# A change to a kernel

A Trainium2 kernel in Tile for eight cores. Each change is traced through the code before it is run; then its result is given, and at the end why.

## The inputs

From the reference program:

~~~python
kernel_name = 'mk_conv_seq_d1_conv_nhwc768_1b4fcf'
_drawn_inputs = setup_float32
def setup_float32(seed: int = 0):
    np.random.seed(seed)
    _w = jnp.asarray
    def _rec_inputs():
        import jax
        import jax.numpy as jnp
        _gk = jax.random.key(0)
        x = -4.65e-05 + 0.9999 * jax.random.normal(jax.random.fold_in(_gk, 1), (4, 128, 128, 768), jnp.float32)
        return x
    x = _rec_inputs()
    def _L0_conv_setup():
        import jax, jax.numpy as jnp
        import numpy as np
        HIDDEN = 768
        NUM_BLOCKS = 8
        BLOCK = HIDDEN // NUM_BLOCKS
        FACTOR = 1
        LAMBDA = 0.01
        SCALE = 0.02
        def _softshrink(v, lam):
            return jnp.sign(v) * jnp.maximum(jnp.abs(v) - lam, 0.0)
        key = jax.random.key(0)
        k0, k1, k2, k3, k4 = jax.random.split(key, 5)
        B, H, W, C = (4, 128, 128, HIDDEN)
        x = jax.random.normal(k0, (B, H, W, C), dtype=jnp.float32)
        w1 = SCALE * jax.random.normal(k1, (2, NUM_BLOCKS, BLOCK, BLOCK * FACTOR), dtype=jnp.float32)
        b1 = SCALE * jax.random.normal(k2, (2, NUM_BLOCKS, BLOCK * FACTOR), dtype=jnp.float32)
        w2 = SCALE * jax.random.normal(k3, (2, NUM_BLOCKS, BLOCK * FACTOR, BLOCK), dtype=jnp.float32)
        b2 = SCALE * jax.random.normal(k4, (2, NUM_BLOCKS, BLOCK), dtype=jnp.float32)
        return {'x': x, 'w1': w1, 'b1': b1, 'w2': w2, 'b2': b2}
    _L0_conv_all = _L0_conv_setup()
    _L0_conv_in = {k: v for k, v in _L0_conv_all.items() if k in ('w1', 'b1', 'w2', 'b2', )}
    del _L0_conv_all
    return {
        "x": x,
        "L0_conv_w1": _L0_conv_in["w1"],
        "L0_conv_b1": _L0_conv_in["b1"],
        "L0_conv_w2": _L0_conv_in["w2"],
        "L0_conv_b2": _L0_conv_in["b2"],
    }
def setup_float32(seed=0):
    import zlib
    import numpy as np
    out = dict(_drawn_inputs(seed))
    spreads = {}
    factors = {'L0_conv_b1': 8.0}
    for name, (base, spread) in spreads.items():
        noise = np.random.default_rng([zlib.crc32(name.encode()), seed]).standard_normal(out[name].shape)
        drawn = base * np.exp(spread * noise) if base else spread * noise
        out[name] = jnp.asarray(drawn.astype(out[name].dtype))
    for name, factor in factors.items():
        out[name] = (out[name] * factor).astype(out[name].dtype)
    return out
def setup_inputs():
    return {k: jnp.asarray(v).astype(jnp.bfloat16) for k, v in setup_float32(0).items()}
~~~

## The kernel

This version passes the check below.

~~~python
import numpy as np
import ml_dtypes
import concourse.bass as bass
from concourse import mybir
from concourse.replica_groups import get_cc_xor_peer_info
BF = mybir.dt.bfloat16
F32 = mybir.dt.float32
ALU = mybir.AluOpType
ACTF = mybir.ActivationFunctionType
POOL = mybir.EngineType.Pool
SP = mybir.EngineType.SP
PE = mybir.EngineType.PE
ACT = mybir.EngineType.Activation
DVE = mybir.EngineType.DVE
N = 128
C = 96
CH = 768
LAM = 0.01
NB = 4
def input_shard_spec():
    blk = ("core_a", "core_b", "hbm")
    return {
        "x": (None, None, None, blk),
        "L0_conv_w1": (None, blk, None, None),
        "L0_conv_b1": (None, blk, None),
        "L0_conv_w2": (None, blk, None, None),
        "L0_conv_b2": (None, blk, None),
    }
def _tables():
    th = 2 * np.pi / N
    s = 1 / np.sqrt(N)
    k = np.arange(N)
    kw = np.arange(65)
    ho = np.arange(1, 64)
    a = th * np.outer(k, kw)
    fwe = np.stack([np.cos(a), -np.sin(a)], -1).reshape(N, 130) * s
    fwo = np.stack([-np.sin(a), -np.cos(a)], -1).reshape(N, 130) * s
    rc = np.concatenate([np.cos(th * np.outer(kw, k)), np.sin(th * np.outer(ho, k))], 0) * s
    rc[0] *= 0.5
    rc[64] *= 0.5
    r5 = np.concatenate([np.cos(th * np.outer(k, kw)), np.sin(th * np.outer(k, ho))], 1) * s
    a2 = th * np.outer(np.arange(64), k)
    sg = (-1.0) ** k
    fe = np.stack([2 * np.cos(a2), -2 * np.sin(a2)], 1) * s
    fo = np.stack([2 * np.sin(a2), 2 * np.cos(a2)], 1) * s
    fe[0, 0], fe[0, 1] = s, sg * s
    fo[0, 0], fo[0, 1] = -sg * s, s
    eye = np.eye(N)
    flip = eye[(-k) % N]
    parts = {
        "fwe": fwe, "fwo": fwo, "rc": rc, "r5": r5,
        "fe": fe.reshape(N, N), "fo": fo.reshape(N, N),
        "me": (eye + flip) / 2, "md": (eye - flip) / 2, "mdn": -(eye - flip) / 2,
        "ih": eye / 2, "ihn": -eye / 2,
    }
    offs, o = {}, 0
    for n, v in parts.items():
        offs[n] = (o, o + v.shape[1])
        o += v.shape[1]
    return np.concatenate(list(parts.values()), 1).astype(ml_dtypes.bfloat16), offs
def kernel(tc, ins, outs):
    nc = tc.nc
    x, out = ins["x"], outs[0]
    tab, offs = _tables()
    xw = x.rearrange("b h w c -> b w h c")
    ow = out.rearrange("b h w c -> b w h c")
    with (
        tc.sbuf_pool(name="const", bufs=1) as cpool,
        tc.sbuf_pool(name="big", bufs=1) as big,
        tc.sbuf_pool(name="raw", bufs=2) as rawp,
        tc.sbuf_pool(name="gs", bufs=4) as gsp,
        tc.sbuf_pool(name="sh", bufs=3) as shp,
        tc.sbuf_pool(name="qs", bufs=2) as qsp,
        tc.psum_pool(name="ps", bufs=8) as pp,
    ):
        ct = cpool.tile([N, tab.shape[1]], BF, name="ct")
        hi = np.float32(ml_dtypes.bfloat16(-LAM))
        lamt = np.repeat([[hi], [-LAM - hi]], 192, 1).astype(ml_dtypes.bfloat16)
        T = {n: ct[:, a:b] for n, (a, b) in offs.items()}
        wm = cpool.tile([C + 1, 2, 192], BF, name="wm")
        w4r = cpool.tile([C + 3, 192], BF, name="w4r")
        w4i = cpool.tile([C, 192], BF, name="w4i")
        xfs = [big.tile([N, N, C], BF, name=f"xf{i}") for i in range(2)]
        a1 = big.tile([C + 1, N, 130], BF, name="a1")
        nc.vector.memset(a1[C:C + 1], 0.0)
        nc.vector.memset(a1[C:C + 1, 0:1, :], 1.0)
        osp = big.tile([N, N, C], BF, name="osp")
        eo = big.tile([N, C, N], BF, name="eo")
        spec = big.tile([N, 384], BF, name="spec")
        o1s = [big.tile([C + 3, 2, 2, N], BF, name=f"o1_{i}") for i in range(4)]
        for t in o1s:
            nc.vector.memset(t[C:C + 3], 1.0)
        stages = [big.tile([N, 8, CH], BF, name=f"stage{i}") for i in range(NB)]
        busy = {"A": 0.0, "V": 0.0}
        def evac(dst, src, n):
            if busy["A"] + n / 1.2 + 52 <= busy["V"] + n / 0.96 + 65:
                busy["A"] += n / 1.2 + 52
                nc.scalar.copy(dst, src)
            else:
                busy["V"] += n / 0.96 + 65
                nc.vector.tensor_copy(dst, src)
        raws = {}
        def fetch(u, q):
            lo, hi = 16 * q + 1, 112 - 16 * q
            n = 15 if q == 3 else 16
            if u == 0:
                if q == 0:
                    nc.sync.dma_start(out=osp[:, 0:1, :], in_=xw[u, :, 0:1, :])
                nc.sync.dma_start(out=osp[:, lo:lo + 16, :], in_=xw[u, :, lo:lo + 16, :])
                nc.scalar.dma_start(out=osp[:, 129 - lo - n:129 - lo, :], in_=xw[u, :, 129 - lo - n:129 - lo, :])
                raws[u, q] = osp[:, lo:lo + 16, :], osp[:, 128 - lo:112 - lo:-1, :], osp[:, 0:1, :]
            else:
                rt = rawp.tile([N, 33, C], BF, name="rt")
                nc.scalar.dma_start(out=rt[:, 0:16, :], in_=xw[u, :, lo:lo + 16, :])
                nc.scalar.dma_start(out=rt[:, 16:32, :], in_=xw[u, :, hi:hi + 16, :])
                if q == 3:
                    nc.scalar.dma_start(out=rt[:, 32:33, :], in_=xw[u, :, 0:1, :])
                raws[u, q] = rt[:, 0:16, :], rt[:, 31:15:-1, :], rt[:, 32:33, :]
        def fold(u, q):
            xf = xfs[u % 2]
            lo = 16 * q + 1
            n = 15 if q == 3 else 16
            ra, rv, r0 = raws.pop((u, q))
            nc.vector.tensor_add(xf[:, lo:lo + 16, :], ra, rv)
            (nc.gpsimd if u else nc.vector).tensor_sub(xf[:, 64 + lo:64 + lo + n, :], ra[:, 0:n], rv[:, 0:n])
            if q == 3:
                nc.gpsimd.tensor_add(xf[:, 0:1, :], r0, r0)
        def s1(u, q):
            xf = xfs[u % 2]
            lo = 16 * q + 1
            ev = list(range(lo, lo + 16)) + ([0] if q == 3 else [])
            od = list(range(64 + lo, 64 + lo + (15 if q == 3 else 16)))
            groups = []
            for lst in (ev, od):
                groups += [lst[g:g + 3] for g in range(0, 15, 3)] + [[r] for r in lst[15:]]
            for g in groups:
                ps = pp.tile([N, 512], F32, name="ps")
                for i, r in enumerate(g):
                    fw = T["fwe"] if r < 65 else T["fwo"]
                    nc.tensor.matmul(ps[0:C, i * 130:(i + 1) * 130], lhsT=xf[:, r, :], rhs=fw, start=True, stop=True)
                m = len(g)
                evac(a1[0:C, g[0]:g[0] + m, :], ps[0:C, 0:m * 130].rearrange("p (a b) -> p a b", a=m), m * 130)
                yield 67 * m
        def mix(kws, gs):
            m = len(kws)
            ps = pp.tile([N, 512], F32, name="ps")
            for i, kw in enumerate(kws):
                o = ps[:, i * 192:(i + 1) * 192]
                nc.tensor.matmul(o, lhsT=a1[:, :, 2 * kw], rhs=wm[:, 0, :], start=True, stop=False)
                nc.tensor.matmul(o, lhsT=a1[0:C, :, 2 * kw + 1], rhs=wm[0:C, 1, :], start=False, stop=True)
            evac(gs[:, 0:m * 192], ps[:, 0:m * 192], m * 192)
        def hdft(m, gs, o1):
            ps = pp.tile([N, 512], F32, name="ps")
            for ri in range(2):
                for i in range(m):
                    nc.tensor.matmul(ps[0:C, (ri * m + i) * N:(ri * m + i + 1) * N],
                                     lhsT=gs[:, i * 192 + ri * C:i * 192 + (ri + 1) * C], rhs=T["rc"],
                                     start=True, stop=True)
            busy["A"] += m * 213 + 52
            nc.scalar.activation(o1[0:C, :, 0:m, :], ps[0:C, 0:2 * m * N].rearrange("p (r a b) -> p r a b", r=2, a=m),
                                 ACTF.Relu)
        def mlp(m, o1):
            ps = pp.tile([N, 512], F32, name="ps")
            for i in range(m):
                o = ps[:, i * 192:(i + 1) * 192]
                nc.tensor.matmul(o, lhsT=o1[:, 0, i, :], rhs=w4r[:], start=True, stop=False)
                nc.tensor.matmul(o, lhsT=o1[0:C, 1, i, :], rhs=w4i[:], start=False, stop=True)
            sh = shp.tile([N, 384], BF, name="sh")
            busy["A"] += m * 160 + 52
            nc.scalar.activation(sh[:, 0:m * 192], ps[:, 0:m * 192], ACTF.Relu)
            return ps, sh
        def shrink(m, dst, ps, sh):
            busy["V"] += m * 200 + 65
            nc.vector.scalar_tensor_tensor(dst, ps[:, 0:m * 192], 2 * LAM, sh[:, 0:m * 192], op0=ALU.add, op1=ALU.min)
        def loop(u):
            todo = [(0, 64)] + [(k, k + 1) for k in range(1, 63, 2)] + [(63,)]
            n = len(todo)
            of = osp[:].rearrange("p s c -> p (s c)")
            gst, o1t, vt = {}, {}, {}
            for i in range(n + 5):
                if 0 <= i - 5:
                    kws = todo[i - 5]
                    dst = spec[:] if i == 5 else of[:, 2 * kws[0] * C:2 * (kws[0] + len(kws)) * C]
                    shrink(len(kws), dst, *vt.pop(i - 5))
                    if i == 5:
                        special()
                if i < n:
                    gst[i] = gsp.tile([N, 384], BF, name="gs")
                    mix(todo[i], gst[i])
                if 0 <= i - 2 < n:
                    o1t[i - 2] = o1s[(u * n + i) % 4]
                    hdft(len(todo[i - 2]), gst.pop(i - 2), o1t[i - 2])
                if 0 <= i - 4 < n:
                    vt[i - 4] = mlp(len(todo[i - 4]), o1t.pop(i - 4))
                yield 1050 if 4 <= i < n else 700
        def special():
            ps = pp.tile([N, 512], F32, name="ps")
            r0, i0, r6, i6 = (spec[:, j * C:(j + 1) * C] for j in range(4))
            nc.tensor.matmul(ps[:, 0:C], lhsT=T["me"], rhs=r0, start=True, stop=False)
            nc.tensor.matmul(ps[:, 0:C], lhsT=T["mdn"], rhs=i6, start=False, stop=True)
            nc.tensor.matmul(ps[:, C:2 * C], lhsT=T["md"], rhs=i0, start=True, stop=False)
            nc.tensor.matmul(ps[:, C:2 * C], lhsT=T["me"], rhs=r6, start=False, stop=True)
            evac(osp[:, 0:2, :], ps[:, 0:2 * C].rearrange("p (a b) -> p a b", a=2), 192)
        def s5(u):
            for g in range(0, C, 4):
                ps = pp.tile([N, 512], F32, name="ps")
                for i in range(4):
                    nc.tensor.matmul(ps[:, i * N:(i + 1) * N], lhsT=osp[:, :, g + i], rhs=T["r5"], start=True, stop=True)
                evac(eo[:, g:g + 4, :], ps[:].rearrange("p (a b) -> p a b", a=4), 512)
                yield
        def s6(u, j):
            xf = xfs[u % 2]
            st = stages[(u * 16 + j) % NB]
            last = j == 15
            h0 = 4 * j + 1
            nq = 3 if last else 4
            eoh = eo[:].rearrange("p c s -> p s c")
            def half(fm, im, col, row, n):
                ps = pp.tile([N, 512], F32, name="ps")
                nc.tensor.matmul(ps[:, 0:n * C], lhsT=T[fm], rhs=eoh[:, col:col + n, :], start=True, stop=False)
                nc.tensor.matmul(ps[:, 0:n * C], lhsT=T[im], rhs=xf[:, row:row + n, :], start=False, stop=True)
                return ps
            P = half("fe", "ih", h0, h0, 4)
            Q = half("fo", "ihn", 64 + h0, 64 + h0, nq)
            busy["A"] += 372
            busy["V"] += 930
            pv = P[:, 0:4 * C].rearrange("p (a b) -> p a b", a=4)
            qs = qsp.tile([N, 4, C], F32, name="qs")
            nc.scalar.copy(qs[:, 0:nq, :], Q[:, 0:nq * C].rearrange("p (a b) -> p a b", a=nq))
            qv = qs[:, 0:nq, :]
            nc.vector.tensor_sub(st[:, 0:nq, 0:C], pv[:, 0:nq], qv)
            if last:
                nc.scalar.copy(st[:, 3:4, 0:C], pv[:, 3:4])
                nc.vector.tensor_add(st[:, 6:3:-1, 0:C], pv[:, 0:nq], qv)
                Z = half("fe", "ih", 0, 0, 1)
                nc.scalar.copy(st[:, 7:8, 0:C], Z[:, 0:C].unsqueeze(1))
            else:
                nc.vector.tensor_add(st[:, 7:3:-1, 0:C], pv, qv)
        with tc.collective(replica_groups=[list(range(8))], shared_outs=[s[:] for s in stages], sems=2 * NB) as cc:
            arr, crd = cc.sems[:NB], cc.sems[NB:]
            stores = {}
            def send(u, j):
                i = u * 16 + j
                b = i % NB
                st = stages[b]
                h0 = 4 * j + 1
                for arm in tc.SwitchCoreId([POOL, SP], n=128):
                    r = arm.logical % 8
                    if r:
                        p = get_cc_xor_peer_info(arm.logical, r)
                        if i >= NB:
                            cc.wait_inc(crd[b], 1, block_collective=True)
                        cc.remote_dma_fused([bass.RemoteDMATransfer(
                            dma_engine_mask=p.peer_dma_mask,
                            pieces=[([st[:, q, 0:C]],
                                     [bass.Dst(st[:, q, r * C:(r + 1) * C], rid=p.peer_routing_id, pnc=p.peer_pid,
                                               write_sem=arr[b].sem)]) for q in range(8)])])
                    else:
                        cc.wait_entry_barrier(synchronizes=[st[:]])
                        tot = sum(bin(get_cc_xor_peer_info(arm.logical + q, q).peer_dma_mask).count("1")
                                  for q in range(1, 8))
                        cc.wait_inc(arr[b], tot, acquire=[st[:]])
                        if j == 15:
                            stores.setdefault((i, arm.logical), []).append(nc.sync.dma_start(out=ow[u, :, 61:68, :], in_=st[:, 0:7, :]))
                            stores.setdefault((i, arm.logical), []).append(nc.sync.dma_start(out=ow[u, :, 0:1, :], in_=st[:, 7:8, :]))
                        else:
                            stores.setdefault((i, arm.logical), []).append(nc.sync.dma_start(out=ow[u, :, h0:h0 + 4, :], in_=st[:, 0:4, :]))
                            stores.setdefault((i, arm.logical), []).append(nc.sync.dma_start(out=ow[u, :, 125 - h0:129 - h0, :], in_=st[:, 4:8, :]))
            def credit(i):
                if i < 0 or i + NB >= 64:
                    return
                b = i % NB
                for arm in tc.SwitchCoreId([POOL], n=128):
                    if arm.logical % 8 == 0:
                        ps = [get_cc_xor_peer_info(arm.logical, q) for q in range(1, 8)]
                        used, ts = 0, []
                        for p in sorted(ps, key=lambda p: bin(p.peer_dma_mask).count("1")):
                            m = p.peer_dma_mask & ~used
                            m &= -m
                            used |= m
                            ts.append(bass.RemoteDMATransfer(dma_engine_mask=m, dsts=[bass.Dst(
                                None, rid=p.peer_routing_id, pnc=p.peer_pid, write_sem=crd[b].sem)]))
                        sig = cc.remote_dma_fused(ts)
                        for d in stores[i, arm.logical]:
                            tc.add_manual_dep(sig.ins, d.ins.name, mybir.DependencyInfo(
                                mybir.DependencyClass.Sync, mybir.DependencyReason.DATA), reason="stage chunk stored")
            def main():
                for q in range(4):
                    fetch(0, q)
                for q in range(4):
                    fold(0, q)
                    run(s1(0, q))
                for k, _ in enumerate(loop(0)):
                    if k in (2, 3, 14, 20):
                        fetch(1, (2, 3, 14, 20).index(k))
                    if k in (12, 18, 24, 30):
                        fold(1, (12, 18, 24, 30).index(k))
                run(s5(0))
                for u in range(4):
                    total, done = (0, 0) if u == 3 else (128 * 67 + 33 * 1050 + 4 * 700, 0)
                    def nxt(u=u):
                        if u < 3:
                            for q in range(4):
                                yield from s1(u + 1, q)
                            yield from loop(u + 1)
                    g = nxt()
                    for j in range(16):
                        s6(u, j)
                        send(u, j)
                        credit(u * 16 + j - 2)
                        if u < 2 and j in (1, 2, 8, 12):
                            fetch(u + 2, (1, 2, 8, 12).index(j))
                        while done < total * j / 15:
                            d = next(g, None)
                            if d is None:
                                break
                            done += d
                        if u < 2 and j % 4 == 3:
                            fold(u + 2, j // 4)
                    for _ in g:
                        pass
                    if u < 3:
                        run(s5(u + 1))
            def run(g):
                for _ in g:
                    pass
            nc.scalar.dma_start(out=ct[:], in_=nc.inline_tensor(tab, name="dft_tables")[:, :])
            w1, w2 = ins["L0_conv_w1"], ins["L0_conv_w2"]
            b1, b2 = ins["L0_conv_b1"], ins["L0_conv_b2"]
            for p in range(2):
                nc.gpsimd.dma_start(out=wm[0:C, 0, p * C:(p + 1) * C], in_=w1[p, 0])
                nc.gpsimd.dma_start(out=wm[C:C + 1, 0, p * C:(p + 1) * C], in_=b1[p])
                nc.gpsimd.dma_start(out=w4r[0:C, p * C:(p + 1) * C], in_=w2[p, 0])
                nc.gpsimd.dma_start(out=w4r[C:C + 1, p * C:(p + 1) * C], in_=b2[p])
            nc.gpsimd.tensor_copy(wm[0:C, 1, C:], wm[0:C, 0, 0:C])
            nc.gpsimd.tensor_scalar_mul(wm[0:C, 1, 0:C], wm[0:C, 0, C:], -1.0)
            nc.gpsimd.tensor_copy(w4i[:, C:], w4r[0:C, 0:C])
            nc.gpsimd.tensor_scalar_mul(w4i[:, 0:C], w4r[0:C, C:], -1.0)
            nc.gpsimd.tensor_scalar_mul(wm[C:C + 1, 0, :], wm[C:C + 1, 0, :], 2 * N ** 0.5)
            nc.gpsimd.dma_start(out=w4r[C + 1:C + 3, :], in_=nc.inline_tensor(lamt, name="lam_rows")[:, :])
            with tc.manual_schedule(engines={PE, ACT, DVE}):
                main()
~~~

## The check

Each version is built for the chip and then run in the instruction-level simulator with its race detector on. The run must end, and the outputs must be finite and agree with the reference within bounds. A version can fail by a data race, a semaphore race, a deadlock, NaN or inf, wrong values, a read of memory that it has not written, or a refusal by the build. The simulator fills memory that was never written with NaN and refuses most reads of bytes that still belong to an earlier tile. Tile gives a tile its slot at its first write; tiles of one tag take their slots in the order in which the code first writes them, while other ready work may be reordered; a deadlock over slots is found when the kernel is built.

## Change 1, to the kernel above

~~~diff
--- before.py
+++ after.py
@@ -67,7 +67,7 @@
     with (
         tc.sbuf_pool(name="const", bufs=1) as cpool,
         tc.sbuf_pool(name="big", bufs=1) as big,
-        tc.sbuf_pool(name="raw", bufs=2) as rawp,
+        tc.sbuf_pool(name="raw", bufs=4) as rawp,
         tc.sbuf_pool(name="gs", bufs=4) as gsp,
         tc.sbuf_pool(name="sh", bufs=3) as shp,
         tc.sbuf_pool(name="qs", bufs=2) as qsp,
@@ -76,20 +76,21 @@
         ct = cpool.tile([N, tab.shape[1]], BF, name="ct")
         hi = np.float32(ml_dtypes.bfloat16(-LAM))
         lamt = np.repeat([[hi], [-LAM - hi]], 192, 1).astype(ml_dtypes.bfloat16)
+        ind = np.zeros((1, N, 130), ml_dtypes.bfloat16)
+        ind[0, 0] = 1
         T = {n: ct[:, a:b] for n, (a, b) in offs.items()}
         wm = cpool.tile([C + 1, 2, 192], BF, name="wm")
         w4r = cpool.tile([C + 3, 192], BF, name="w4r")
         w4i = cpool.tile([C, 192], BF, name="w4i")
         xfs = [big.tile([N, N, C], BF, name=f"xf{i}") for i in range(2)]
         a1 = big.tile([C + 1, N, 130], BF, name="a1")
-        nc.vector.memset(a1[C:C + 1], 0.0)
-        nc.vector.memset(a1[C:C + 1, 0:1, :], 1.0)
+        nc.gpsimd.dma_start(out=a1[C:C + 1], in_=nc.inline_tensor(ind, name="row0_mask")[:, :, :])
         osp = big.tile([N, N, C], BF, name="osp")
         eo = big.tile([N, C, N], BF, name="eo")
         spec = big.tile([N, 384], BF, name="spec")
         o1s = [big.tile([C + 3, 2, 2, N], BF, name=f"o1_{i}") for i in range(4)]
         for t in o1s:
-            nc.vector.memset(t[C:C + 3], 1.0)
+            nc.gpsimd.memset(t[C:C + 3], 1.0)
         stages = [big.tile([N, 8, CH], BF, name=f"stage{i}") for i in range(NB)]
         busy = {"A": 0.0, "V": 0.0}
         def evac(dst, src, n):
@@ -101,38 +102,39 @@
                 nc.vector.tensor_copy(dst, src)
         raws = {}
         def fetch(u, q):
-            lo, hi = 16 * q + 1, 112 - 16 * q
-            n = 15 if q == 3 else 16
+            lo = 8 * q + 1
+            n = 7 if q == 7 else 8
             if u == 0:
-                if q == 0:
+                if q == 7:
                     nc.sync.dma_start(out=osp[:, 0:1, :], in_=xw[u, :, 0:1, :])
-                nc.sync.dma_start(out=osp[:, lo:lo + 16, :], in_=xw[u, :, lo:lo + 16, :])
+                nc.sync.dma_start(out=osp[:, lo:lo + 8, :], in_=xw[u, :, lo:lo + 8, :])
                 nc.scalar.dma_start(out=osp[:, 129 - lo - n:129 - lo, :], in_=xw[u, :, 129 - lo - n:129 - lo, :])
-                raws[u, q] = osp[:, lo:lo + 16, :], osp[:, 128 - lo:112 - lo:-1, :], osp[:, 0:1, :]
+                raws[u, q] = osp[:, lo:lo + 8, :], osp[:, 128 - lo:120 - lo:-1, :], osp[:, 0:1, :]
             else:
-                rt = rawp.tile([N, 33, C], BF, name="rt")
-                nc.scalar.dma_start(out=rt[:, 0:16, :], in_=xw[u, :, lo:lo + 16, :])
-                nc.scalar.dma_start(out=rt[:, 16:32, :], in_=xw[u, :, hi:hi + 16, :])
-                if q == 3:
-                    nc.scalar.dma_start(out=rt[:, 32:33, :], in_=xw[u, :, 0:1, :])
-                raws[u, q] = rt[:, 0:16, :], rt[:, 31:15:-1, :], rt[:, 32:33, :]
+                rt = rawp.tile([N, 17, C], BF, name="rt")
+                nc.scalar.dma_start(out=rt[:, 0:8, :], in_=xw[u, :, lo:lo + 8, :])
+                nc.scalar.dma_start(out=rt[:, 8:16, :], in_=xw[u, :, 121 - lo:129 - lo, :])
+                if q == 7:
+                    nc.scalar.dma_start(out=rt[:, 16:17, :], in_=xw[u, :, 0:1, :])
+                raws[u, q] = rt[:, 0:8, :], rt[:, 15:7:-1, :], rt[:, 16:17, :]
         def fold(u, q):
             xf = xfs[u % 2]
-            lo = 16 * q + 1
-            n = 15 if q == 3 else 16
+            lo = 8 * q + 1
+            n = 7 if q == 7 else 8
             ra, rv, r0 = raws.pop((u, q))
-            nc.vector.tensor_add(xf[:, lo:lo + 16, :], ra, rv)
+            (nc.gpsimd if u == 1 else nc.vector).tensor_add(xf[:, lo:lo + 8, :], ra, rv)
             (nc.gpsimd if u else nc.vector).tensor_sub(xf[:, 64 + lo:64 + lo + n, :], ra[:, 0:n], rv[:, 0:n])
-            if q == 3:
+            if q == 7:
                 nc.gpsimd.tensor_add(xf[:, 0:1, :], r0, r0)
         def s1(u, q):
             xf = xfs[u % 2]
-            lo = 16 * q + 1
-            ev = list(range(lo, lo + 16)) + ([0] if q == 3 else [])
-            od = list(range(64 + lo, 64 + lo + (15 if q == 3 else 16)))
-            groups = []
-            for lst in (ev, od):
-                groups += [lst[g:g + 3] for g in range(0, 15, 3)] + [[r] for r in lst[15:]]
+            lo = 8 * q + 1
+            ev = list(range(lo, lo + 8)) + ([0] if q == 7 else [])
+            od = list(range(64 + lo, 64 + lo + (7 if q == 7 else 8)))
+            groups = [lst[g:g + 3] for lst in (ev, od) for g in (0, 3, 6)]
+            if q < 7:
+                groups[2].append(None)
+            groups = [[r for r in g if r is not None] for g in groups]
             for g in groups:
                 ps = pp.tile([N, 512], F32, name="ps")
                 for i, r in enumerate(g):
@@ -182,8 +184,8 @@
                     kws = todo[i - 5]
                     dst = spec[:] if i == 5 else of[:, 2 * kws[0] * C:2 * (kws[0] + len(kws)) * C]
                     shrink(len(kws), dst, *vt.pop(i - 5))
-                    if i == 5:
-                        special()
+                if i == 8:
+                    special()
                 if i < n:
                     gst[i] = gsp.tile([N, 384], BF, name="gs")
                     mix(todo[i], gst[i])
@@ -285,22 +287,24 @@
                             tc.add_manual_dep(sig.ins, d.ins.name, mybir.DependencyInfo(
                                 mybir.DependencyClass.Sync, mybir.DependencyReason.DATA), reason="stage chunk stored")
             def main():
-                for q in range(4):
+                for q in range(8):
                     fetch(0, q)
-                for q in range(4):
+                for q in range(8):
                     fold(0, q)
                     run(s1(0, q))
+                at = (2, 3, 4, 5, 12, 16, 20, 24)
                 for k, _ in enumerate(loop(0)):
-                    if k in (2, 3, 14, 20):
-                        fetch(1, (2, 3, 14, 20).index(k))
-                    if k in (12, 18, 24, 30):
-                        fold(1, (12, 18, 24, 30).index(k))
+                    for q in range(8):
+                        if k == at[q]:
+                            fetch(1, q)
+                        if k == at[q] + 7:
+                            fold(1, q)
                 run(s5(0))
                 for u in range(4):
                     total, done = (0, 0) if u == 3 else (128 * 67 + 33 * 1050 + 4 * 700, 0)
                     def nxt(u=u):
                         if u < 3:
-                            for q in range(4):
+                            for q in range(8):
                                 yield from s1(u + 1, q)
                             yield from loop(u + 1)
                     g = nxt()
@@ -308,15 +312,15 @@
                         s6(u, j)
                         send(u, j)
                         credit(u * 16 + j - 2)
-                        if u < 2 and j in (1, 2, 8, 12):
-                            fetch(u + 2, (1, 2, 8, 12).index(j))
+                        if u < 2 and j % 2 == 0:
+                            fetch(u + 2, j // 2)
                         while done < total * j / 15:
                             d = next(g, None)
                             if d is None:
                                 break
                             done += d
-                        if u < 2 and j % 4 == 3:
-                            fold(u + 2, j // 4)
+                        if u < 2 and j % 2 == 1:
+                            fold(u + 2, j // 2)
                     for _ in g:
                         pass
                     if u < 3:
~~~

### Trace

1. Hunks in order.
 - `rawp` goes from `bufs=2` to 4.
 - A host array `ind` is added. A gpsimd DMA of it replaces the two vector memsets of row `a1[C:C+1]`. The memset of the `o1s` rows moves to gpsimd.
 - `fetch` uses eight chunks of 8 columns, with `rt` as `[N, 17, C]`.
 - `fold` uses eight chunks, and its add runs on gpsimd for `u == 1`.
 - `s1` forms its groups in a new way.
 - `special()` moves from loop trip 5 to trip 8.
 - `main` gets eight-way fetch and fold schedules, both in `loop(0)` and in the sends loop.

2. Space, in bytes per partition.
 - ct has 260 + 4·128 + 5·128 = 1412 columns, 2824 B. wm is 768, w4r 384, w4i 384, which makes 4360.
 - xf is 49152, a1 33280, osp 24576, eo 24576, spec 768, o1s 4096, stages 49152. Running total 189960.
 - gs is 3072, sh 2304, qs 3072. Running total 198408.
 - rt is 4·17·96·2 = 13056, against 12672 before. Total 211464.
 - The Trainium skill's SBUF page gives about 208 KiB usable, 212992 B. About 1.5 KB remains and growth is 384 B, so the sum fits.

3. The mask row. `ind` has shape (1, 128, 130), is zero everywhere, and `ind[0, 0] = 1` sets all 130 columns of row 0. That equals the old pair of memsets. The DMA writes partition 96 of a1 with matching dtype and shape. Its reader is `lhsT=a1[:, :, 2 * kw]`, for which Tile derives the wait. This DMA covers only partition 96; partitions 0 to 95 of a1 depend on `s1` alone.

4. `nc.gpsimd.memset(t[C:C + 3], 1.0)` writes SBUF partitions 96 to 98. The operand is not in PSUM, so it is legal. Its later readers are the `mlp` matmuls, ordered through the tile. Closed.

5. Fetch for u = 0.
 - q=0: lo=1, low columns 1..8, high slice 120:128, reversed view 127:119:-1.
 - q=3: lo=25, low 25..32, high 96:104.
 - q=7: lo=57, n=7, low 57..64, high 65:72, reversed view 71:63:-1, which is 71 down to 64.
 - Column 0 arrives at q=7, and all fetches come before the folds. Columns 0..127 are all covered and each w is paired with 128−w. Closed by `osp[:, 128 - lo:120 - lo:-1, :]`.

6. Fetch for u ≥ 1. At q=0 `rt[:, 8:16]` holds columns 120..127, and `rt[:, 15:7:-1]` yields 127..120. At q=7 the source slice is 64:72 and slot 16 holds column 0. Slot 16 is read only under `if q == 7`. Every read byte has been written.

7. Fold. Targets are 8q+1..8q+8 and 65+8q upward. q=7 writes 57..64 and 121..127, plus row 0 from `r0`. All 128 rows of xf are written, row 0 included. The gpsimd operands are SBUF tiles. Closed.

8. Can four rt slots deadlock?
 - In `loop(0)`, q 0..3 are fetched at k=2..5 and folded at 9..12. q=4 is fetched at k=12; in the inner `for q` the fold of q=3 falls in the same trip, and three slots were already folded.
 - q=5 at 16 and later come after further folds (q=4 at 19), so at most four are live.
 - In the sends loop, fetch is at even j and fold at odd j, so one or two are live. Closed.

9. Does a fold for u+2 overwrite xf rows that `s6` still needs? `s6(u, j)` reads rows 4j+1..4j+4 and 65+4j upward. Fold q runs after j = 2q+1 and writes 8q+1..8q+8, exactly the rows just consumed. Row 0 is read by Z at j=15, before fold q=7 in program order, and Tile tracks the WAR. Closed.

10. `special()` at i=8. `spec` is written at i=5 by `shrink`, and the following shrinks write osp from row 2 upward. Rows 0 and 1 are needed only by `s5`, after the loop. With n=33 the range is 38 trips, so i=8 occurs. Closed.

11. The groups in `s1`.
 - For q=0, `ev` is 1..8, giving [1,2,3], [4,5,6], [7,8]. `None` is appended to `groups[2]` and then filtered out, so it has no effect. `od` is 65..72 with the same split.
 - A middle trip, q=4, gives 33..40 and 97..104, all consecutive.
 - For q=7, `ev` is `list(range(57, 65)) + [0]`, nine entries. The slices at 0, 3, 6 give [57,58,59], [60,61,62] and [63,64,0]. `od` is 121..127, giving 3, 3, 1.

12. Does the group [63,64,0] land where its rows belong? The evacuation is `evac(a1[0:C, g[0]:g[0] + m, :], ...)`, with g[0]=63 and m=3, so it writes rows 63, 64 and 65. The third PSUM block, from `xf[:, 0, :]`, goes to a1 row 65 instead of row 0. In the old code `[[r] for r in lst[15:]]` made [64] and [0] separate groups, so row 0 was evacuated alone. Nothing in the new lines splits the zero off.

13. Consequences.
 - Row 65 was written at q=0 by the odd group [65,66,67] and is overwritten at q=7, so the odd data for w=1 is lost.
 - Does anything else write `a1[0:C, 0, :]`? The only writers of a1 are the mask DMA, on partition 96, and this `evac`, whose starting rows run from 1 upward. So partitions 0..95 of row 0 are never written in any batch.

14. The first reader is `mix` in `loop(0)`, trip 0, kws=(0, 64): `lhsT=a1[:, :, 2 * kw]` spans all 128 rows, row 0 included, on partitions 0..96. These 96 partitions at row 0 are unwritten, so the matmul takes memory no instruction filled. a1 is the only tile of its tag and its pool is open from the start, so no earlier tile's data is there and the simulator's fill is NaN. Such an operand would also carry NaN into PSUM for output row 0.

15. Ranking. The unwritten row 0 is certain on every schedule and on the first `mix`, before any send. The clobbered row 65 would give wrong values, but it is met with or after that read. The symptom might be reported as NaN, yet the cause is a read of memory never written. No race, slot cycle or space fault was found elsewhere. The forecast is a failure at the first `mix`, as an uninitialised read.

Verdict before the run: it reads memory that it has not written, or goes out of bounds (chance of passing: 3 in 100).

### Result

The version read memory that it had not written, or went out of bounds.

~~~text
concourse.bass_interp.WorkerFailure: Worker process crashed during simulation: 1 (exit code 1), 2 (exit code 1), 3 (exit code 1), 4 (exit code 1), 5 (exit code 1), 6 (exit code 1), 7 (exit code 1), 8 (exit code 1)
Worker 1 raised RuntimeError: Attempt to read data for sbuf tensor a1_121 (id: 12) accessed memory that's partially uninitialized
(The other workers' errors are in this exception's `raised`, and on stderr.)
~~~

## Trying a fix

Steps 12 to 14 found it: the partially uninitialized tensor `a1_121` that worker 1 reports is `a1`, whose row 0 on partitions 0 to 95 stays unwritten because the group [63, 64, 0] evacuates to rows 63 to 65. Row 0 needs a group of its own.

~~~diff
--- before.py
+++ after.py
@@ -130,10 +130,9 @@
             xf = xfs[u % 2]
             lo = 8 * q + 1
-            ev = list(range(lo, lo + 8)) + ([0] if q == 7 else [])
+            ev = list(range(lo, lo + 8))
             od = list(range(64 + lo, 64 + lo + (7 if q == 7 else 8)))
             groups = [lst[g:g + 3] for lst in (ev, od) for g in (0, 3, 6)]
-            if q < 7:
-                groups[2].append(None)
-            groups = [[r for r in g if r is not None] for g in groups]
+            if q == 7:
+                groups.append([0])
             for g in groups:
                 ps = pp.tile([N, 512], F32, name="ps")
~~~

Every group is now a consecutive run, and at q=7 the list ends with [0], so `a1` rows 0 to 127 are each written once per batch and row 65 keeps its odd data. That trip has seven groups instead of six, which adds one short-lived `ps` tile. SBUF is unchanged. Values after the first `mix` were never reached, so a hidden fault in the new fold or fetch schedule remains possible, but the recounted columns and slots fit. Chance of passing: 91 in 100.

The patched version passed the check.

The run confirms the cause and the patch: the first `mix` no longer reads unwritten bytes, and the outputs agree within bounds. The patched version was not run on a chip. The patch cures the fault and gives up no part of the change, which keeps its eight chunks and four `rt` slots. It costs one more `ps` tile and one more evacuation per batch.

## Why change 1 failed

The rule is the check's own: a plain matmul's read of memory that the version has not written is refused. It met this code because `evac(a1[0:C, g[0]:g[0] + m, :], ...)` takes its rows from the group's first entry and length, so every group must be a consecutive run. Before the change, `[[r] for r in lst[15:]]` kept `[64]` and `[0]` as separate groups. A chip would be harmed too: the code leaves row 0 undefined on partitions 0 to 95 and row 65 wrong, giving wrong results (not run).

The trace in hindsight. The forecast was right. Steps 11 to 14 decided it.

Step 8 is false in two details, though its bound of four slots holds. The fetch of q=5 at k=16 comes before the fold of q=4 at k=19, not after it, so two chunks are live there. In the sends loop each chunk is folded before the next is fetched, so in code order at most one is live, not two.

The second fault named, the overwritten row 65, is absent from the patched version, since `[0]` is its own group there. The passing run also supports the closures on slots, space and the moved `special()` in the simulator.

To carry over. When a loop's chunk size changes and groups are re-sliced, check that each group still holds consecutive indices wherever the destination is computed from `g[0]` and the length, above all for an index appended out of sequence.
